# A change to a kernel

A Trainium2 kernel in Tile for eight cores. Each change is traced through the code before it is run; then its result is given, and at the end why.

## The inputs

From the reference program:

~~~python
kernel_name = 'mk_adaln_d1_jaxref_r8_e8062f'
~~~

The reference program's inputs, by name, type and shape, before any split over the cores:

~~~text
L0_attn_src: bfloat16 [4, 1024, 128]
L0_attn_ln1_g: bfloat16 [128]
L0_attn_ln1_b: bfloat16 [128]
L0_attn_ln2_g: bfloat16 [128]
L0_attn_ln2_b: bfloat16 [128]
L0_attn_W1: bfloat16 [128, 512]
L0_attn_b1: bfloat16 [512]
L0_attn_W2: bfloat16 [512, 128]
L0_attn_b2: bfloat16 [128]
L0_ffn_gate_w: bfloat16 [8, 128]
L0_ffn_w1: bfloat16 [8, 512, 128]
L0_ffn_b1: bfloat16 [8, 512]
L0_ffn_w2: bfloat16 [8, 128, 512]
L0_ffn_b2: bfloat16 [8, 128]
L0_ffn_sw1: bfloat16 [512, 128]
L0_ffn_sb1: bfloat16 [512]
L0_ffn_sw2: bfloat16 [128, 512]
L0_ffn_sb2: bfloat16 [128]
L0_c: bfloat16 [4, 128]
L0_wmod: bfloat16 [128, 768]
~~~

## The kernel

This version passes the check below.

~~~python
import numpy as np
import ml_dtypes
from concourse import bass, mybir
from concourse.libnrt import (
    PhysicalAddress,
    get_dma_mask_from_physical,
    logical_to_physical_core_id,
)
BF = mybir.dt.bfloat16
F32 = mybir.dt.float32
I32 = mybir.dt.int32
ACT = mybir.ActivationFunctionType
OP = mybir.AluOpType
AX = mybir.AxisListType
ET = mybir.EngineType
def input_shard_spec():
    return {
        "L0_attn_src": (("core_a", "core_b"), None, None),
        "L0_c": (("core_a", "core_b"), None),
    }
def _consts():
    ident = np.eye(128, dtype=np.float32)
    a = np.arange(128)[:, None]
    b = np.arange(64)[None, :]
    band = ((b <= a) & (a <= b + 64)).astype(np.float32)
    perm = np.zeros((2, 128, 128), np.float32)
    nsum = np.zeros((2, 128, 128), np.float32)
    for t in range(2):
        for gg in range(2):
            for r in range(32):
                perm[t, 32 * (2 * t + gg) + r, 64 * gg + r] = 1.0
            for i in range(4):
                head = 4 * (2 * t + gg) + i
                nsum[t, 8 * head : 8 * head + 8, 64 * gg + 32 + i] = -1.0
    mean = np.eye(128, dtype=np.float32)
    mean[127, :] = -1.0
    mean[:, 127] = 0.0
    wide = np.concatenate([ident, band, -1.0e30 * (1.0 - band), perm[0], perm[1], nsum[0], nsum[1], mean], axis=1)
    r = np.arange(128)
    cols = np.zeros((128, 12), np.float32)
    for gg in range(2):
        for i in range(4):
            q = r - 64 * gg
            cols[:, 4 * gg + i] = ((q >= 8 * i) & (q < 8 * i + 8)) | (q == 32 + i)
    q = r % 64
    cols[:, 8] = q < 32
    cols[:, 9] = (q >= 32) & (q < 36)
    cols[:, 10] = r < 127
    cols[:, 11] = r == 127
    par = np.zeros((2, 128, 10), np.float32)
    for h in range(2):
        t = 64 * np.arange(8)[None, :] + np.arange(128)[:, None]
        ok = (t >= 32) & (t < 544)
        if h == 1:
            ok |= t < 32
        else:
            ok |= t >= 544
        par[h, :, :8] = ok
        par[h, :, 8] = h
        par[h, :, 9] = 1 - h
    wide = np.concatenate([wide.astype(ml_dtypes.bfloat16), cols.view(ml_dtypes.bfloat16)], axis=1)
    return wide, par.reshape(256, 10)
def kernel(tc, ins, outs):
    nc = tc.nc
    V, S, G, T, Y = nc.vector, nc.scalar, nc.gpsimd, nc.tensor, nc.sync
    out = outs[0]
    wide_np, par_np = _consts()
    wide_d = nc.inline_tensor(wide_np, name="k_wide")
    par_d = nc.inline_tensor(par_np, name="k_par")
    x = ins["L0_attn_src"].rearrange("b s d -> (b s) d")
    pid = V.partition_id()
    hb = pid % 2
    with (
        tc.sbuf_pool(name="sb", bufs=1) as sb,
        tc.psum_pool(name="ps", bufs=1) as ps,
    ):
        BUFS = {"big": 2, "hd": 2, "o": 1, "y": 1, "tp0": 1, "tp1": 1}
        def bank(shape, tag, dt=F32):
            return ps.tile(shape, dt, name="ps_" + tag, tag=tag, bufs=BUFS[tag])
        def tp_tile(h, shape):
            return bank(shape, "tp%d" % h, BF)
        xm = sb.tile([128, 4, 128], BF, name="xm")
        xnh = sb.tile([128, 128], BF, name="xnh")
        ones = sb.tile([128, 128], BF, name="ones")
        xa = sb.tile([128, 8, 128], BF, name="xa")
        xh = sb.tile([64, 128], BF, name="xh")
        par2 = sb.tile([128, 2, 10], F32, name="par2")
        par = sb.tile([128, 10], F32, name="par")
        wide = sb.tile([128, 920], BF, name="wide")
        kc = sb.tile([128, 10], F32, name="kc")
        onec = sb.tile([128, 1], BF, name="onec")
        SEL = sb.tile([128, 2, 2, 128], BF, name="SEL")
        ccol = sb.tile([128, 1], BF, name="ccol")
        wmod = sb.tile([128, 768], BF, name="wmod")
        rst = sb.tile([128, 128], BF, name="rst")
        bz = sb.tile([128, 9, 512], BF, name="bz")
        zero = sb.tile([128, 512], BF, name="zero")
        b2a = sb.tile([128, 128], BF, name="b2a")
        b2r = sb.tile([128, 128], BF, name="b2r")
        g2b = sb.tile([128, 2, 128], BF, name="g2b")
        W1 = sb.tile([128, 512], BF, name="W1")
        W2 = sb.tile([128, 4, 128], BF, name="W2")
        w1T = sb.tile([128, 9, 512], BF, name="w1T")
        w2T = sb.tile([128, 4, 9, 128], BF, name="w2T")
        every = sb.tile([128, 7, 2, 2, 128], BF, name="every")
        G.memset(kc[:, 0:1], float(np.exp(-1.0)))
        G.memset(kc[:, 1:2], 1e-5)
        G.memset(kc[:, 2:4], -0.5)
        for k, v in enumerate((1.0, 0.0, 1.0, 0.0, 1.44, 0.09)):
            G.memset(kc[:, 4 + k : 5 + k], v)
        G.memset(onec[:], 1.0)
        G.memset(xnh[:], 0.0)
        for t_ in (b2a, b2r, rst):
            G.memset(t_[:], 0.0)
        V.memset(bz[:], 0.0)
        G.memset(zero[:], 0.0)
        G.memset(ones[:], 1.0)
        G.memset(SEL[:], 0.0)
        S.preload_act_table_set("natural_log_exp_and_others")
        def row(name):
            return ins[name].rearrange("(a d) -> a d", a=1)
        Y.dma_start(out=xa[:], in_=x.rearrange("(i p) d -> p i d", p=128))
        Y.dma_start(out=xh[:], in_=x[480:544, :])
        Y.dma_start(out=par2[:], in_=par_d.rearrange("(h p) n -> p h n", h=2))
        S.dma_start(out=ccol[:], in_=ins["L0_c"].rearrange("a (p o) -> p (a o)", o=1))
        S.dma_start(out=wmod[:], in_=ins["L0_wmod"][:, :])
        S.dma_start(out=wide[:], in_=wide_d[:, :])
        def load_w1(lo, hi):
            src = ins["L0_ffn_sw1"][:, :] if lo == 8 else ins["L0_ffn_w1"][lo:hi].rearrange("e f d -> (e f) d")
            Y.dma_start_transpose(out=w1T[:, lo:hi, :].rearrange("p e f -> p (e f)").unsqueeze(1), in_=src)
        def load_w2(lo, hi):
            src = ins["L0_ffn_sw2"][:, :] if lo == 8 else ins["L0_ffn_w2"][lo:hi].rearrange("e d f -> (e d) f")
            Y.dma_start_transpose(out=w2T[:, :, lo:hi, :].rearrange("p c e d -> p c (e d)"), in_=src)
        load_w1(8, 9)
        load_w1(0, 2)
        Y.dma_start(out=bz[127:128, 8, :], in_=row("L0_ffn_sb1"))
        Y.dma_start(out=bz[127:128, 0:8, :], in_=ins["L0_ffn_b1"].rearrange("(a e) f -> a e f", a=1))
        load_w2(8, 9)
        Y.dma_start(out=g2b[:, 0, :], in_=ins["L0_attn_ln2_g"][:].partition_broadcast(128))
        Y.dma_start(out=g2b[:, 1, :], in_=ins["L0_attn_ln2_b"][:].partition_broadcast(128))
        Y.dma_start(out=b2a[0:8, :], in_=ins["L0_ffn_b2"][:, :])
        Y.dma_start(out=b2a[8:9, :], in_=row("L0_ffn_sb2"))
        Y.dma_start(out=b2r[0:1, :], in_=row("L0_attn_b2"))
        Y.dma_start(out=rst[0:1, :], in_=row("L0_attn_ln1_g"))
        Y.dma_start(out=rst[1:2, :], in_=row("L0_attn_ln1_b"))
        Y.dma_start(out=rst[2:10, :], in_=ins["L0_ffn_gate_w"][:, :])
        Y.dma_start(out=rst[10:14, :], in_=ins["L0_attn_b1"].rearrange("(c p) -> c p", p=128))
        Y.dma_start(out=W1[:], in_=ins["L0_attn_W1"][:, :])
        Y.dma_start(out=W2[:], in_=ins["L0_attn_W2"].rearrange("(c p) d -> p c d", p=128))
        load_w2(0, 2)
        load_w1(2, 8)
        load_w2(2, 8)
        cols = wide[:, 896:920].bitcast(F32)
        mean = wide[:, 768:896]
        ident = wide[:, 0:128]
        band = wide[:, 128:192]
        negb = wide[:, 192:256]
        perm = [wide[:, 256:384], wide[:, 384:512]]
        nsum = [wide[:, 512:640], wide[:, 640:768]]
        def rstd(out_, var):
            S.activation(out=out_, in_=var, func=ACT.Ln, bias=kc[0 : out_.shape[0], 1:2])
            S.activation(out=out_, in_=out_, func=ACT.Exp, scale=-0.5)
        def stats(mv, src, name):
            p = src.shape[0]
            st = sb.tile([128, 6], F32, name=name)
            V.bn_stats(out=st[0:p, :], in_=src)
            V.bn_aggr(out=mv, in_=st[0:p, :])
        th = sb.tile([128, 1], F32, name="th")
        sil = sb.tile([128, 3], BF, name="sil")
        mv1 = sb.tile([128, 5, 2], F32, name="mv1")
        rs1 = sb.tile([128, 5], F32, name="rs1")
        nm1 = sb.tile([128, 5], F32, name="nm1")
        st1 = sb.tile([128, 5, 6], F32, name="st1")
        xn = sb.tile([128, 4, 128], BF, name="xn")
        cs = sb.tile([128, 4], F32, name="cs")
        halo = sb.tile([128, 2, 2], F32, name="halo")
        lim = sb.tile([128, 2], F32, name="lim")
        okb = sb.tile([128, 2], BF, name="okb")
        oki = sb.tile([1, 1], I32, name="oki")
        hT = [sb.tile([128, 320], BF, name="hT%d" % h) for h in range(2)]
        sq = [sb.tile([128, 256], BF, name="sq%d" % h) for h in range(2)]
        rows = sb.tile([128, 2, 128], F32, name="rows")
        arow = sb.tile([128, 2, 128], F32, name="arow")
        G.tensor_tensor(out=th[:], in0=kc[:, 0:1], in1=ccol[:], op=OP.pow)
        def warm(n, w=512, tag="hd"):
            wp = bank([128, 512], tag)
            for _ in range(n):
                T.matmul(wp[:, 0:w], lhsT=zero[:, 0:128], rhs=zero[:, 0:w], start=True, stop=True)
        with tc.manual_schedule(engines={ET.DVE, ET.Activation, ET.PE}):
            V.memset(mv1[:, 4, :], 1.0)
            V.tensor_copy(out=xm[:], in_=xa[:, bass.ds(hb * 4, 4), :])
            V.bn_stats(out=st1[:, 0, :], in_=xm[:, 0, :])
            V.bn_stats(out=st1[:, 1, :], in_=xm[:, 1, :])
            V.tensor_scalar(out=th[:], in0=th[:], scalar1=1.0, scalar2=None, op0=OP.add)
            V.bn_stats(out=st1[0:64, 4, :], in_=xh[:])
            V.reciprocal(out=th[:], in_=th[:])
            V.bn_stats(out=st1[:, 2, :], in_=xm[:, 2, :])
            V.tensor_tensor(out=sil[:, 0:1], in0=ccol[:], in1=th[:], op=OP.mult)
            V.tensor_tensor(out=th[:], in0=ccol[:], in1=th[:], op=OP.mult)
            V.bn_stats(out=st1[:, 3, :], in_=xm[:, 3, :])
            V.tensor_tensor(out=th[:], in0=th[:], in1=sil[:, 0:1], op=OP.subtract)
            V.bn_aggr(out=mv1[:, 0, :], in_=st1[:, 0, :])
            V.bn_aggr(out=mv1[:, 1, :], in_=st1[:, 1, :])
            V.tensor_copy(out=sil[:, 1:2], in_=th[:])
            V.bn_aggr(out=mv1[0:64, 4, :], in_=st1[0:64, 4, :])
            V.bn_aggr(out=mv1[:, 2, :], in_=st1[:, 2, :])
            V.tensor_tensor(out=sil[:, 2:3], in0=th[:], in1=sil[:, 1:2], op=OP.subtract)
            V.bn_aggr(out=mv1[:, 3, :], in_=st1[:, 3, :])
            rstd(rs1[:], mv1[:, :, 1])
            modp = bank([128, 4], "o")
            for k, src in enumerate((1, 0, 4, 3)):
                for q in range(3):
                    T.matmul(modp[:, k : k + 1], lhsT=wmod[:, 128 * src : 128 * src + 128], rhs=sil[:, q : q + 1], start=(q == 0), stop=(q == 2))
            V.tensor_copy(out=par[:], in_=par2[:, bass.ds(hb, 1), :].rearrange("p a n -> p (a n)"))
            V.scalar_tensor_tensor(out=nm1[:], in0=mv1[:, :, 0], scalar=-1.0, in1=rs1[:], op0=OP.mult, op1=OP.mult)
            V.tensor_scalar(out=xn[:, 0, :], in0=xm[:, 0, :], scalar1=mv1[:, 0, 0:1], scalar2=rs1[:, 0:1], op0=OP.subtract, op1=OP.mult)
            V.tensor_scalar(out=xn[:, 1, :], in0=xm[:, 1, :], scalar1=mv1[:, 1, 0:1], scalar2=rs1[:, 1:2], op0=OP.subtract, op1=OP.mult)
            for i in (2, 3):
                S.activation(out=xn[:, i, :], in_=xm[:, i, :], func=ACT.Identity, scale=rs1[:, i : i + 1], bias=nm1[:, i : i + 1])
            V.tensor_tensor(out=cs[:], in0=modp[:], in1=kc[:, 4:8], op=OP.add)
            V.tensor_scalar(out=xnh[0:64, :], in0=xh[:], scalar1=mv1[0:64, 4, 0:1], scalar2=rs1[0:64, 4:5], op0=OP.subtract, op1=OP.mult)
            V.tensor_tensor(out=lim[:], in0=cs[:, 0:2], in1=cs[:, 0:2], op=OP.mult)
            V.tensor_tensor(out=okb[:], in0=lim[:], in1=kc[:, 8:10], op=OP.is_le)
            Mx = sb.tile([128, 128], BF, name="Mx")
            G.tensor_scalar(out=Mx[:], in0=mean, scalar1=cs[:, 2:3], scalar2=None, op0=OP.mult)
            G.tensor_copy(out=Mx[:, 127:128], in_=cs[:, 3:4])
            for s_ in range(2):
                V.tensor_scalar(out=halo[:, s_, :], in0=cs[:, 0:2], scalar1=par[:, 8 + s_ : 9 + s_], scalar2=None, op0=OP.mult)
            okp = bank([128, 1], "y")
            tp = tp_tile(0, [128, 640])
            tph = tp[:, 512:640]
            for i in range(2):
                T.transpose(tp[:, 128 * i : 128 * i + 128], xn[:, i, :], ident)
            T.transpose(tph, xnh[:], ident)
            T.transpose(tp[:, 256:384], xn[:, 2, :], ident)
            T.matmul(okp[:], lhsT=okb[:, 0:1].to_broadcast([128, 128]), rhs=onec[:], start=True, stop=False)
            T.matmul(okp[:], lhsT=okb[:, 1:2].to_broadcast([128, 128]), rhs=onec[:], start=False, stop=True)
            T.transpose(tp[:, 384:512], xn[:, 3, :], ident)
            warm(2)
            tphs = tph[:, bass.ds(32 - hb * 32, 32)]
            V.tensor_copy(out=oki[:], in_=okp[0:1, :])
            V.tensor_scalar(out=hT[0][:, 32:320], in0=tp[:, 0:288], scalar1=cs[:, 0:1], scalar2=cs[:, 1:2], op0=OP.mult, op1=OP.add)
            V.tensor_scalar(out=hT[0][:, 0:32], in0=tphs, scalar1=halo[:, 0, 0:1], scalar2=halo[:, 0, 1:2], op0=OP.mult, op1=OP.add)
            V.tensor_tensor(out=sq[0][:], in0=hT[0][:, 32:288], in1=hT[0][:, 32:288], op=OP.mult)
            S.activation(out=sq[1][:], in_=tp[:, 256:512], func=ACT.Square, scale=cs[:, 0:1], bias=cs[:, 1:2])
            S.activation(out=hT[1][:, 0:288], in_=tp[:, 224:512], func=ACT.Identity, scale=cs[:, 0:1], bias=cs[:, 1:2])
            ops0 = [bank([128, 320], "big") for _ in range(2)]
            for t in range(2):
                T.matmul(ops0[t][:], lhsT=perm[t], rhs=hT[0][:], start=True, stop=False)
            warm(1, 256)
        def fold(e, tag):
            wp = bank([128, 512], tag)
            T.matmul(wp[:], lhsT=Mx[:], rhs=w1T[:, e, :], start=True, stop=True)
            return wp
        def fold2(e, tag):
            wp = bank([128, 512], tag)
            T.matmul(wp[:], lhsT=ident, rhs=bz[:, e, :], start=True, stop=False)
            T.matmul(wp[:], lhsT=Mx[:], rhs=w1T[:, e, :], start=False, stop=True)
            return wp
        def folded2(e, wp):
            S.copy(out=w1T[:, e, :], in_=wp[:])
        def folded(e, wp):
            V.tensor_tensor(out=w1T[:, e, :], in0=wp[:], in1=bz[:, e, :], op=OP.add)
        okr = nc.values_load(oki[0:1, 0:1], engines=[ET.PE, ET.DVE, ET.Pool], min_val=0, max_val=256)
        with tc.If(okr < 256):
            hm = sb.tile([128, 16], F32, name="hm")
            V.tensor_reduce(out=hm[:], in_=ident.rearrange("p (h d) -> p h d", d=8), axis=AX.X, op=OP.add)
            neg = sb.tile([128, 192], F32, name="neg")
            G.memset(neg[:], 0.0)
            G.affine_select(out=neg[:], in_=neg[:], pattern=[[1, 192]], compare_op=OP.is_ge, fill=-3.0e38, base=0, channel_multiplier=-1)
            G.affine_select(out=neg[:], in_=neg[:], pattern=[[-1, 192]], compare_op=OP.is_ge, fill=-3.0e38, base=64, channel_multiplier=1)
            for h in range(2):
                for i in range(2):
                    mx = sb.tile([128, 16], F32, name="mx", tag="mx", bufs=2)
                    for hd in range(16):
                        hq = sb.tile([128, 128], BF, name="hq", tag="hq", bufs=2)
                        V.tensor_scalar(out=hq[:], in0=hT[h][:, 32 + 128 * i : 160 + 128 * i], scalar1=hm[:, hd : hd + 1], scalar2=None, op0=OP.mult)
                        sc = bank([128, 192], "hd")
                        T.matmul(sc[:], lhsT=hq[:], rhs=hT[h][:, 128 * i : 128 * i + 192], start=True, stop=True)
                        sm = sb.tile([128, 192], F32, name="sm", tag="sm", bufs=2)
                        V.tensor_tensor(out=sm[:], in0=sc[:], in1=neg[:], op=OP.add)
                        V.tensor_reduce(out=mx[:, hd : hd + 1], in_=sm[:], axis=AX.X, op=OP.max)
                    mf = sb.tile([128, 16, 8], BF, name="mf", tag="mf", bufs=2)
                    V.memset(mf[:], 0.0)
                    V.tensor_copy(out=mf[:, :, 0], in_=mx[:])
                    mt = tp_tile(1, [128, 128])
                    T.transpose(mt[:], mf[:].rearrange("p h d -> p (h d)"), ident)
                    V.tensor_copy(out=sq[h][:, 128 * i : 128 * i + 128], in_=mt[:])
        mv2 = [sb.tile([128, 2, 2], F32, name="mv2%d" % h) for h in range(2)]
        KA = [sb.tile([128, 2, 320], BF, name="KA%d" % h) for h in range(2)]
        QR = [sb.tile([128, 2, 256], BF, name="QR%d" % h) for h in range(2)]
        QX = [sb.tile([128, 2, 8, 256], BF, name="QX%d" % h) for h in range(2)]
        VW = [sb.tile([128, 4, 16, 9], BF, name="VW%d" % h) for h in range(2)]
        def keys(h, t, src):
            S.activation(out=KA[h][:, t, :], in_=src[:], func=ACT.Identity, scale=cols[:, 8:9], bias=cols[:, 9:10])
        def expand(h, i):
            if h == 0 and i == 7:
                S.activation(out=QX[h][:, :, i, :], in_=QR[h][:], func=ACT.Identity, scale=cols[:, i : i + 1])
            else:
                V.tensor_scalar(out=QX[h][:, :, i, :], in0=QR[h][:], scalar1=cols[:, i : i + 1], scalar2=None, op0=OP.mult)
        def values_t(h):
            tpv = tp_tile(1 - h, [128, 4, 128])
            for j in range(4):
                T.transpose(tpv[:, j, :], hT[h][:, 64 * j : 64 * j + 128], ident)
            return tpv
        def values(h, tpv):
            V.tensor_copy(out=VW[h][:, :, :, 0:8], in_=tpv[:].rearrange("p j (h d) -> p j h d", d=8))
            G.tensor_copy(out=VW[h][:, :, :, 8], in_=par[:, 4 * h : 4 * h + 4].unsqueeze(2).to_broadcast([128, 4, 16]))
        def score(h, u):
            j, t = divmod(u, 2)
            big = bank([128, 8, 64], "hd" if (h, u) in ((0, 3), (0, 5), (0, 7), (1, 2)) else "big")
            pe_mask = True
            T.matmul(big[:], lhsT=KA[h][:, t, 64 * j : 64 * j + 128], rhs=QX[h][:, t, :, 64 * j : 64 * j + 64], start=True, stop=not pe_mask)
            P2 = sb.tile([128, 8, 64], BF, name="P2", tag="P2", bufs=6)
            if pe_mask:
                T.matmul(big[:], lhsT=ident, rhs=negb.unsqueeze(1).to_broadcast([128, 8, 64]), start=False, stop=True)
                S.activation(out=P2[:], in_=big[:], func=ACT.Exp)
            else:
                P = sb.tile([128, 8, 64], BF, name="P", tag="P", bufs=3)
                S.activation(out=P[:], in_=big[:], func=ACT.Exp)
                V.tensor_tensor(out=P2[:], in0=P[:], in1=band.unsqueeze(1).to_broadcast([128, 8, 64]), op=OP.mult)
            return P2
        def weigh(h, u, P2, oT):
            j, t = divmod(u, 2)
            for i in range(4):
                pr = 4 * t + i
                T.matmul(
                    oT[:, j % 2, pr, :],
                    lhsT=P2[:, 2 * i : 2 * i + 2, :].rearrange("p a q -> p (a q)"),
                    rhs=VW[h][:, j, 2 * pr : 2 * pr + 2, :].rearrange("p a d -> p (a d)"),
                    start=True, stop=True,
                )
        def normalise(h, ti, oT):
            n = normal(h, ti, oT)
            next(n)
            return next(n)
        def normal(h, ti, oT):
            rden = sb.tile([128, 2, 8, 2], F32, name="rden%d%d" % (h, ti))
            att = sb.tile([128, 2, 8, 2, 8], BF, name="att%d%d" % (h, ti))
            o5 = oT[:].rearrange("p w a (b d) -> p w a b d", d=9)
            V.reciprocal(out=rden[:], in_=o5[:, :, :, :, 8])
            yield
            for w in range(2):
                V.tensor_tensor(out=att[:, w], in0=o5[:, w, :, :, 0:8], in1=rden[:, w].unsqueeze(3).to_broadcast([128, 8, 2, 8]), op=OP.mult)
            yield att
        def merge(h, ti, att, y1):
            T.matmul(y1[:, ti, :], lhsT=hT[h][:, 32 + 128 * ti : 160 + 128 * ti], rhs=ident, start=True, stop=False)
            for hp in range(2):
                dst = y1[:, ti, :].rearrange("p (a b d) -> p a b d", b=2, d=8)[:, :, hp, :]
                for w in range(2):
                    T.matmul(dst, lhsT=SEL[:, w, hp, :], rhs=att[:, w, :, hp, :], start=False, stop=(w == 1 and hp == 1))
            if h == 0:
                stats(mv2[h][:, ti, :], y1[:, ti, :], "st2%d%d" % (h, ti))
        def rstd2(out_, mv, name):
            if name.endswith("0"):
                return rstd(out_, mv[:, :, 1])
            ve = sb.tile([128, 2], F32, name=name)
            G.tensor_scalar(out=ve[:], in0=mv[:, :, 1], scalar1=1e-5, scalar2=None, op0=OP.add)
            G.tensor_tensor(out=out_, in0=ve[:], in1=kc[:, 2:4], op=OP.pow)
        acc = [sb.tile([128, 2, 128], F32, name="acc%d" % h) for h in range(2)]
        xT = [sb.tile([128, 256], BF, name="xT%d" % h) for h in range(2)]
        h4T = [sb.tile([128, 256], BF, name="h4T%d" % h) for h in range(2)]
        def chain(h, y1):
            rs2 = sb.tile([128, 2], F32, name="rs2%d" % h)
            rstd2(rs2[:], mv2[h], "ve2%d" % h)
            xn2 = sb.tile([128, 2, 128], BF, name="xn2%d" % h)
            yield
            tp2 = tp_tile(1, [128, 2, 128])
            for i in range(2):
                V.tensor_scalar(out=xn2[:, i, :], in0=y1[:, i, :], scalar1=mv2[h][:, i, 0:1], scalar2=rs2[:, i : i + 1], op0=OP.subtract, op1=OP.mult)
            yield
            for i in range(2):
                T.transpose(tp2[:, i, :], xn2[:, i, :], ident)
            x1T = sb.tile([128, 256], BF, name="x1T%d" % h)
            yield
            V.tensor_scalar(out=x1T[:], in0=tp2[:].rearrange("p i n -> p (i n)"), scalar1=RT[:, 0:1], scalar2=RT[:, 1:2], op0=OP.mult, op1=OP.add)
            f1 = sb.tile([128, 4, 256], BF, name="f1%d" % h)
            yield
            fb = [bank([128, 2, 256], ("hd", "tp1")[c2]) for c2 in range(2)]
            for c in (2, 0, 3, 1):
                T.matmul(fb[c // 2][:, c % 2, :], lhsT=W1[:, 128 * c : 128 * c + 128], rhs=x1T[:], start=True, stop=True)
            yield
            for c in (2, 3):
                S.activation(out=f1[:, c, :], in_=fb[1][:, c % 2, :], func=ACT.Relu, bias=BT[:, c : c + 1])
            for c in (0, 1):
                V.tensor_scalar(out=f1[:, c, :], in0=fb[0][:, c, :], scalar1=BT[:, c : c + 1], scalar2=0.0, op0=OP.add, op1=OP.max)
            yield
            y2 = bank([128, 2, 128], "hd")
            mv3 = sb.tile([128, 2, 2], F32, name="mv3%d" % h)
            st3 = sb.tile([128, 2, 6], F32, name="st3%d" % h)
            rs3 = sb.tile([128, 2], F32, name="rs3%d" % h)
            T.matmul(y2[:], lhsT=ones[:], rhs=b2r[:].unsqueeze(1).to_broadcast([128, 2, 128]), start=True, stop=False)
            for i in range(2):
                T.matmul(y2[:, i, :], lhsT=x1T[:, 128 * i : 128 * i + 128], rhs=ident, start=False, stop=False)
                for c in range(4):
                    T.matmul(y2[:, i, :], lhsT=f1[:, c, 128 * i : 128 * i + 128], rhs=W2[:, c, :], start=False, stop=(i == 1 and c == 3))
            yield
            for i in range(2):
                V.bn_stats(out=st3[:, i, :], in_=y2[:, i, :])
            for i in range(2):
                V.bn_aggr(out=mv3[:, i, :], in_=st3[:, i, :])
            rstd2(rs3[:], mv3, "ve3%d" % h)
            yn = sb.tile([128, 2, 128], F32, name="yn%d" % h)
            mv4 = sb.tile([128, 2, 2], F32, name="mv4%d" % h)
            st4 = sb.tile([128, 2, 6], F32, name="st4%d" % h)
            rs4 = sb.tile([128, 2], F32, name="rs4%d" % h)
            yield
            for i in range(2):
                V.scalar_tensor_tensor(out=yn[:, i, :], in0=y2[:, i, :], scalar=mv3[:, i, 0:1], in1=Grow[:], op0=OP.subtract, op1=OP.mult)
            yield
            for i in range(2):
                V.scalar_tensor_tensor(out=acc[h][:, i, :], in0=yn[:, i, :], scalar=rs3[:, i : i + 1], in1=xB[:, 2 * h + i, :], op0=OP.mult, op1=OP.add)
            for i in range(2):
                V.bn_stats(out=st4[:, i, :], in_=acc[h][:, i, :])
            for i in range(2):
                V.bn_aggr(out=mv4[:, i, :], in_=st4[:, i, :])
            rstd2(rs4[:], mv4, "ve4%d" % h)
            xn4 = sb.tile([128, 2, 128], BF, name="xn4%d" % h)
            yield
            tp4 = tp_tile(1, [128, 2, 128])
            for i in range(2):
                V.tensor_scalar(out=xn4[:, i, :], in0=acc[h][:, i, :], scalar1=mv4[:, i, 0:1], scalar2=rs4[:, i : i + 1], op0=OP.subtract, op1=OP.mult)
            yield
            for i in range(2):
                T.transpose(tp4[:, i, :], xn4[:, i, :], ident)
            yield
            V.tensor_scalar(out=xT[h][:], in0=tp4[:].rearrange("p i n -> p (i n)"), scalar1=cols[:, 10:11], scalar2=cols[:, 11:12], op0=OP.mult, op1=OP.add)
            V.tensor_scalar(out=h4T[h][:], in0=tp4[:].rearrange("p i n -> p (i n)"), scalar1=cs[:, 2:3], scalar2=cs[:, 3:4], op0=OP.mult, op1=OP.add)
        WE = [sb.tile([128, 2, 9], F32, name="we%d" % h) for h in range(2)]
        WET = [sb.tile([128, 2, 128], BF, name="weT%d" % h) for h in range(2)]
        WEB = [sb.tile([128, 2, 128], BF, name="web%d" % h) for h in range(2)]
        for h in range(2):
            G.memset(WEB[h][:], 0.0)
        def gate(h):
            we, weT = WE[h], WET[h]
            gp = bank([128, 2, 8], "tp0")
            for i in range(2):
                T.matmul(gp[:, i, :], lhsT=h4T[h][:, 128 * i : 128 * i + 128], rhs=gwT[:], start=True, stop=True)
            lg = sb.tile([128, 2, 8], F32, name="lg%d" % h)
            m8 = sb.tile([128, 2, 8], F32, name="m8%d" % h)
            ex = sb.tile([128, 2, 8], F32, name="ex%d" % h)
            en = sb.tile([128, 2, 8], F32, name="en%d" % h)
            den = sb.tile([128, 2], F32, name="den%d" % h)
            lr = sb.tile([128, 2, 8], F32, name="lr%d" % h)
            web = WEB[h]
            yield
            V.tensor_copy(out=lg[:], in_=gp[:])
            for i in range(2):
                V.max(out=m8[:, i, :], in_=lg[:, i, :])
            yield
            V.tensor_tensor(out=ex[:], in0=lg[:], in1=m8[:, :, 0:1].to_broadcast([128, 2, 8]), op=OP.subtract)
            S.activation(out=ex[:], in_=ex[:], func=ACT.Tanh, scale=0.5)
            V.memset(m8[:, :, 2:8], 3.0e38)
            for i in range(2):
                V.match_replace(out=lr[:, i, :], in_to_replace=m8[:, i, :], in_values=lg[:, i, :], imm_value=-3.0e38)
            yield
            V.memset(we[:, :, 8:9], 1.0)
            V.tensor_tensor(out=lr[:], in0=lr[:], in1=lg[:], op=OP.not_equal)
            yield
            V.tensor_scalar(out=en[:], in0=ex[:], scalar1=-1.0, scalar2=1.0, op0=OP.mult, op1=OP.add)
            yield
            V.reciprocal(out=en[:], in_=en[:])
            yield
            V.scalar_tensor_tensor(out=ex[:], in0=ex[:], scalar=1.0, in1=en[:], op0=OP.add, op1=OP.mult)
            yield
            V.tensor_reduce(out=den[:], in_=ex[:], axis=AX.X, op=OP.add)
            yield
            V.reciprocal(out=den[:], in_=den[:])
            yield
            V.tensor_tensor(out=ex[:], in0=ex[:], in1=den[:].unsqueeze(2).to_broadcast([128, 2, 8]), op=OP.mult)
            yield
            V.tensor_tensor(out=we[:, :, 0:8], in0=ex[:], in1=lr[:], op=OP.mult)
            V.tensor_copy(out=web[:, :, 0:9], in_=we[:])
            yield
            tpw = tp_tile(0, [128, 2, 128])
            for i in range(2):
                T.transpose(tpw[:, i, :], web[:, i, :], ident)
            yield
            V.tensor_copy(out=weT[:], in_=tpw[:])
        fin = [sb.tile([128, 2, 128], BF, name="fin%d" % h) for h in range(2)]
        order = [0, 1, 2, 8, 3, 4, 5, 6, 7]
        hids, counts = {}, {"y": 0, "h": 0}
        def hidden(h, e, part):
            if h == 0:
                if part == 0:
                    hids[h, e] = sb.tile([128, 4, 256], BF, name="hid", tag="hid", bufs=4)
                hid = hids[h, e]
                hd = bank([128, 2, 256], "big")
                for u in range(2):
                    c = 2 * part + u
                    T.matmul(hd[:, u, :], lhsT=w1T[:, e, 128 * c : 128 * c + 128], rhs=xT[0][:], start=True, stop=True)
                S.activation(out=hid[:, 2 * part : 2 * part + 2, :], in_=hd[:], func=ACT.Gelu)
            else:
                hid = hids[h, e, part] = sb.tile([128, 4, 128], BF, name="hidb", tag="hidb", bufs=8)
                hd = bank([128, 4, 128], ("big", "hd")[counts["h"] // 2 % 2])
                counts["h"] += 1
                for c in range(4):
                    T.matmul(hd[:, c, :], lhsT=w1T[:, e, 128 * c : 128 * c + 128], rhs=xT[1][:, 128 * part : 128 * part + 128], start=True, stop=True)
                S.activation(out=hid[:], in_=hd[:], func=ACT.Gelu)
        yps = {}
        def project(h, e, i):
            if h == 0:
                if i == 0:
                    yps[e] = bank([128, 2, 128], ("o", "y")[counts["y"] % 2])
                    counts["y"] += 1
                dst, hid = yps[e][:, i, :], hids[h, e][:, :, 128 * i : 128 * i + 128]
            else:
                yb = bank([128, 128], ("o", "y", "tp1")[counts["y"] % 3])
                counts["y"] += 1
                dst, hid = yb[:], hids[h, e, i][:]
            for c in range(4):
                T.matmul(dst, lhsT=hid[:, c, :], rhs=w2T[:, c, e, :], start=(c == 0), stop=(c == 3 and e != 8))
            if e == 8:
                T.matmul(dst, lhsT=WET[h][:, i, :], rhs=b2a[:], start=False, stop=True)
            return lambda: V.scalar_tensor_tensor(
                out=(fin if e == order[-1] else acc)[h][:, i, :], in0=dst, scalar=WE[h][:, i, e : e + 1], in1=acc[h][:, i, :], op0=OP.mult, op1=OP.add
            )
        def y1_tile():
            return bank([128, 2, 128], "hd")
        with tc.manual_schedule(engines={ET.DVE, ET.Activation, ET.PE}):
            for t in range(2):
                T.matmul(ops0[t][:, 32:288], lhsT=nsum[t], rhs=sq[0][:], start=False, stop=True)
            for t in range(2):
                S.copy(out=QR[0][:, t, :], in_=ops0[t][:, 32:288])
            tpvA = values_t(0)
            rowp = bank([128, 2, 128], "y")
            for k, src in enumerate((2, 5)):
                for q in range(3):
                    T.matmul(rowp[:, k, :], lhsT=sil[:, q : q + 1].to_broadcast([128, 128]), rhs=wmod[:, 128 * src : 128 * src + 128], start=(q == 0), stop=(q == 2))
            for t in range(2):
                keys(0, t, ops0[t])
            for i in range(8):
                expand(0, i)
            S.copy(out=rows[:], in_=rowp[:])
            S.activation(out=arow[:], in_=rowp[:], func=ACT.Abs)
            g1 = sb.tile([128, 2, 128], F32, name="g1")
            gbr = sb.tile([128, 128], BF, name="gbr")
            G.tensor_scalar(out=arow[:], in0=arow[:], scalar1=0.25, scalar2=None, op0=OP.max)
            G.tensor_scalar(out=g1[:], in0=rows[:], scalar1=0.0, scalar2=2.0, op0=OP.is_ge, op1=OP.mult)
            G.tensor_scalar(out=g1[:], in0=g1[:], scalar1=-1.0, scalar2=None, op0=OP.add)
            G.tensor_tensor(out=g1[:], in0=g1[:], in1=arow[:], op=OP.mult)
            G.tensor_copy(out=gbr[:], in_=g1[:, 1, :])
            for w in range(2):
                for hp in range(2):
                    G.tensor_copy(out=SEL[64 * hp : 64 * hp + 64, w, hp, 64 * w : 64 * w + 64], in_=wide[64 * hp : 64 * hp + 64, 64 * hp : 64 * hp + 64])
            Grow = sb.tile([128, 128], BF, name="Grow")
            Brow = sb.tile([128, 128], F32, name="Brow")
            G.tensor_tensor(out=Grow[:], in0=g1[:, 0, :], in1=g2b[:, 0, :], op=OP.mult)
            G.tensor_tensor(out=Brow[:], in0=g1[:, 0, :], in1=g2b[:, 1, :], op=OP.mult)
            xB = sb.tile([128, 4, 128], F32, name="xB")
            G.tensor_tensor(out=xB[:], in0=xm[:], in1=Brow[:].unsqueeze(1).to_broadcast([128, 4, 128]), op=OP.add)
            G.tensor_tensor(out=b2a[:], in0=b2a[:], in1=g1[:, 1, :], op=OP.mult)
            for e in (8, 0, 1, 2, 3, 4, 5, 6, 7):
                G.tensor_tensor(out=w2T[:, :, e, :], in0=w2T[:, :, e, :], in1=gbr[:].unsqueeze(1).to_broadcast([128, 4, 128]), op=OP.mult)
            values(0, tpvA)
            w8 = fold(8, "hd")
            w0 = fold(0, "hd")
            p, q = {}, {}
            p[0] = score(0, 0)
            V.tensor_scalar(out=hT[1][:, 288:320], in0=tphs, scalar1=halo[:, 1, 0:1], scalar2=halo[:, 1, 1:2], op0=OP.mult, op1=OP.add)
            p[1] = score(0, 1)
            ops1 = []
            for t in range(2):
                ops1.append(bank([128, 320], ("tp0", "y")[t]))
                T.matmul(ops1[t][:], lhsT=perm[t], rhs=hT[1][:], start=True, stop=False)
                T.matmul(ops1[t][:, 32:288], lhsT=nsum[t], rhs=sq[1][:], start=False, stop=True)
                V.tensor_copy(out=QR[1][:, t, :], in_=ops1[t][:, 32:288])
            folded(8, w8)
            folded(0, w0)
            p[2] = score(0, 2)
            oT0 = bank([128, 2, 8, 18], "o")
            weigh(0, 0, p[0], oT0)
            keys(1, 0, ops1[0])
            p[3] = score(0, 3)
            weigh(0, 1, p[1], oT0)
            tpb = tp_tile(1, [128, 128])
            T.transpose(tpb[:], rst[:], ident)
            RT = sb.tile([128, 2], F32, name="RT")
            BT = sb.tile([128, 4], F32, name="BT")
            gwT = sb.tile([128, 8], BF, name="gwT")
            for i in range(4):
                expand(1, i)
            p[4] = score(0, 4)
            weigh(0, 2, p[2], oT0)
            tpvB = values_t(1)
            keys(1, 1, ops1[1])
            p[5] = score(0, 5)
            weigh(0, 3, p[3], oT0)
            for i in range(4, 8):
                expand(1, i)
            V.tensor_copy(out=RT[:], in_=tpb[:, 0:2])
            V.tensor_copy(out=gwT[:], in_=tpb[:, 2:10])
            V.tensor_copy(out=BT[:], in_=tpb[:, 10:14])
            att0 = normalise(0, 0, oT0)
            p[6] = score(0, 6)
            oT1 = bank([128, 2, 8, 18], "y")
            weigh(0, 4, p[4], oT1)
            p[7] = score(0, 7)
            weigh(0, 5, p[5], oT1)
            y1A = y1_tile()
            merge(0, 0, att0, y1A)
            w1 = fold(1, "tp1")
            weigh(0, 6, p[6], oT1)
            weigh(0, 7, p[7], oT1)
            q[0] = score(1, 0)
            q[1] = score(1, 1)
            q[2] = score(1, 2)
            att1 = normalise(0, 1, oT1)
            values(1, tpvB)
            folded(1, w1)
            merge(0, 1, att1, y1A)
            w5 = fold2(5, "tp1")
            rs2 = sb.tile([128, 2], F32, name="rs20")
            rstd(rs2[:], mv2[0][:, :, 1])
            folded2(5, w5)
            w2 = fold(2, "hd")
            q[3] = score(1, 3)
            xn2 = sb.tile([128, 2, 128], BF, name="xn20")
            tp2 = tp_tile(0, [128, 2, 128])
            for i in range(2):
                V.tensor_scalar(out=xn2[:, i, :], in0=y1A[:, i, :], scalar1=mv2[0][:, i, 0:1], scalar2=rs2[:, i : i + 1], op0=OP.subtract, op1=OP.mult)
            for i in range(2):
                T.transpose(tp2[:, i, :], xn2[:, i, :], ident)
            x1T = sb.tile([128, 256], BF, name="x1T0")
            V.tensor_scalar(out=x1T[:], in0=tp2[:].rearrange("p i n -> p (i n)"), scalar1=RT[:, 0:1], scalar2=RT[:, 1:2], op0=OP.mult, op1=OP.add)
            q[4] = score(1, 4)
            oT = bank([128, 2, 8, 18], "o")
            for u in range(4):
                weigh(1, u, q[u], oT)
            f1 = sb.tile([128, 4, 256], BF, name="f10")
            fb = [bank([128, 2, 256], ("y", "tp1")[c2]) for c2 in range(2)]
            for c in (2, 0, 3, 1):
                T.matmul(fb[c // 2][:, c % 2, :], lhsT=W1[:, 128 * c : 128 * c + 128], rhs=x1T[:], start=True, stop=True)
            folded(2, w2)
            w6 = fold2(6, "hd")
            for c in (2, 3):
                S.activation(out=f1[:, c, :], in_=fb[1][:, c % 2, :], func=ACT.Relu, bias=BT[:, c : c + 1])
            for c in (0, 1):
                V.tensor_scalar(out=f1[:, c, :], in0=fb[0][:, c, :], scalar1=BT[:, c : c + 1], scalar2=0.0, op0=OP.add, op1=OP.max)
            att0 = normalise(1, 0, oT)
            folded2(6, w6)
            y2 = bank([128, 2, 128], "tp0")
            T.matmul(y2[:], lhsT=ones[:], rhs=b2r[:].unsqueeze(1).to_broadcast([128, 2, 128]), start=True, stop=False)
            for i in range(2):
                T.matmul(y2[:, i, :], lhsT=x1T[:, 128 * i : 128 * i + 128], rhs=ident, start=False, stop=False)
            mv3 = sb.tile([128, 2, 2], F32, name="mv30")
            rs3 = sb.tile([128, 2], F32, name="rs30")
            for i in range(2):
                for c in (0, 2, 1, 3):
                    T.matmul(y2[:, i, :], lhsT=f1[:, c, 128 * i : 128 * i + 128], rhs=W2[:, c, :], start=False, stop=(i == 1 and c == 3))
            q[5] = score(1, 5)
            w3 = fold2(3, "tp1")
            st3 = sb.tile([128, 2, 6], F32, name="st30")
            for i in range(2):
                V.bn_stats(out=st3[:, i, :], in_=y2[:, i, :])
            for i in range(2):
                V.bn_aggr(out=mv3[:, i, :], in_=st3[:, i, :])
            rstd(rs3[:], mv3[:, :, 1])
            folded2(3, w3)
            q[6] = score(1, 6)
            oT = bank([128, 2, 8, 18], "o")
            weigh(1, 4, q[4], oT)
            q[7] = score(1, 7)
            weigh(1, 5, q[5], oT)
            w7 = fold2(7, "y")
            yn = sb.tile([128, 2, 128], F32, name="yn0")
            mv4 = sb.tile([128, 2, 2], F32, name="mv40")
            st4 = sb.tile([128, 2, 6], F32, name="st40")
            rs4 = sb.tile([128, 2], F32, name="rs40")
            for i in range(2):
                V.scalar_tensor_tensor(out=yn[:, i, :], in0=y2[:, i, :], scalar=mv3[:, i, 0:1], in1=Grow[:], op0=OP.subtract, op1=OP.mult)
            for i in range(2):
                V.scalar_tensor_tensor(out=acc[0][:, i, :], in0=yn[:, i, :], scalar=rs3[:, i : i + 1], in1=xB[:, i, :], op0=OP.mult, op1=OP.add)
            for i in range(2):
                V.bn_stats(out=st4[:, i, :], in_=acc[0][:, i, :])
            for i in range(2):
                V.bn_aggr(out=mv4[:, i, :], in_=st4[:, i, :])
            rstd(rs4[:], mv4[:, :, 1])
            folded2(7, w7)
            dum = sb.tile([128, 2], F32, name="dum")
            S.activation(out=dum[:], in_=rs4[:], func=ACT.Gelu)
            weigh(1, 6, q[6], oT)
            weigh(1, 7, q[7], oT)
            y1B = y1_tile()
            merge(1, 0, att0, y1B)
            w4 = fold(4, "tp1")
            warm(3)
            nb = normal(1, 1, oT)
            next(nb)
            xn4 = sb.tile([128, 2, 128], BF, name="xn40")
            tp4 = tp_tile(0, [128, 2, 128])
            for i in range(2):
                V.tensor_scalar(out=xn4[:, i, :], in0=acc[0][:, i, :], scalar1=mv4[:, i, 0:1], scalar2=rs4[:, i : i + 1], op0=OP.subtract, op1=OP.mult)
                T.transpose(tp4[:, i, :], xn4[:, i, :], ident)
            att1 = next(nb)
            st2 = sb.tile([128, 2, 6], F32, name="st21")
            V.bn_stats(out=st2[:, 0, :], in_=y1B[:, 0, :])
            merge(1, 1, att1, y1B)
            V.tensor_scalar(out=xT[0][:], in0=tp4[:].rearrange("p i n -> p (i n)"), scalar1=cols[:, 10:11], scalar2=cols[:, 11:12], op0=OP.mult, op1=OP.add)
            V.tensor_scalar(out=h4T[0][:], in0=tp4[:].rearrange("p i n -> p (i n)"), scalar1=cs[:, 2:3], scalar2=cs[:, 3:4], op0=OP.mult, op1=OP.add)
            acts = []
            def accumulate(n):
                for _ in range(n):
                    acts.pop(0)()
            ga_, cb_ = gate(0), chain(1, y1B)
            units = [(e, i) for i in range(2) for e in order]
            def step(g):
                next(g, None)
            def h(k, part):
                hidden(0, order[k], part)
            def p(k, part):
                acts.append(project(0, order[k], part))
            def hb(*ks):
                for k in ks:
                    hidden(1, *units[k])
            h(0, 0)
            h(0, 1)
            V.bn_stats(out=st2[:, 1, :], in_=y1B[:, 1, :])
            for i in range(2):
                V.bn_aggr(out=mv2[1][:, i, :], in_=st2[:, i, :])
            step(cb_)
            step(ga_)
            step(ga_)
            h(1, 0)
            step(ga_)
            step(ga_)
            h(1, 1)
            folded(4, w4)
            for _ in range(3):
                step(ga_)
            p(0, 0)
            h(2, 0)
            p(0, 1)
            h(2, 1)
            step(cb_)
            p(1, 0)
            h(3, 0)
            step(ga_)
            step(cb_)
            step(ga_)
            step(ga_)
            step(cb_)
            p(1, 1)
            h(3, 1)
            step(ga_)
            step(cb_)
            accumulate(2)
            step(ga_)
            step(cb_)
            h(4, 0)
            step(ga_)
            accumulate(2)
            p(2, 0)
            h(4, 1)
            p(2, 1)
            step(cb_)
            h(5, 0)
            p(3, 0)
            accumulate(2)
            h(5, 1)
            p(3, 1)
            step(cb_)
            step(cb_)
            h(6, 0)
            accumulate(2)
            p(4, 0)
            h(6, 1)
            p(4, 1)
            step(cb_)
            h(7, 0)
            p(5, 0)
            accumulate(2)
            h(7, 1)
            p(5, 1)
            step(cb_)
            h(8, 0)
            h(8, 1)
            p(6, 0)
            p(6, 1)
            step(cb_)
            step(cb_)
            gb_ = gate(1)
            hb(0)
            step(gb_)
            accumulate(2)
            step(gb_)
            hb(1)
            step(gb_)
            p(7, 0)
            p(7, 1)
            step(gb_)
            accumulate(1)
            step(gb_)
            accumulate(1)
            step(gb_)
            hb(2)
            step(gb_)
            hb(3)
            step(gb_)
            accumulate(1)
            step(gb_)
            p(8, 0)
            p(8, 1)
            step(gb_)
            accumulate(1)
            step(gb_)
            hb(4, 5)
            counts["y"] = 1
            acts.append(project(1, *units[0]))
            step(gb_)
            accumulate(1)
            step(gb_)
            accumulate(1)
            done = 1
            for k in range(6, len(units) + 1):
                if k < len(units):
                    hb(k)
                for _ in range(2 if k - done > 2 else 1):
                    while len(acts) > 1:
                        acts.pop(0)()
                    acts.append(project(1, *units[done]))
                    done += 1
            while done < len(units):
                acts.append(project(1, *units[done]))
                acts.pop(0)()
                done += 1
            for f in acts:
                f()
        def dest(lo, hi, h, i):
            return out.rearrange("b (r h i p) d -> p (b r) h i d", r=2, h=2, p=128)[:, lo:hi, h, i, :]
        for h in range(2):
            for i in range(2):
                S.dma_start(out=dest(0, 1, h, i), in_=fin[h][:, i : i + 1, :])
        G.tensor_copy(out=every[0:1, 0, 0, 0, 0:2], in_=h4T[0][0:1, 0:2])
        with tc.collective(replica_groups=[list(range(8))], shared_outs=[every[:]], sems=3) as cc:
            for arm in tc.SwitchCoreId([ET.Pool, ET.SP], n=256):
                rank = arm.logical % 8
                par_ = arm.node_id_4 & 1
                base = arm.logical - rank
                phys = [logical_to_physical_core_id(base + r, par_, trn_type="TRN2") for r in range(8)]
                masks = [get_dma_mask_from_physical(phys[r], phys[0]) for r in range(8)]
                root = PhysicalAddress.from_phys(phys[0], node_id=arm.node_id_4)
                if rank == 0:
                    cc.wait_entry_barrier(synchronizes=[every[:]])
                inc = sum(bin(m).count("1") for m in masks[1:])
                for k, (h, tiles) in enumerate(((0, (0, 1)), (1, (0,)), (1, (1,)))):
                    ii = slice(tiles[0], tiles[-1] + 1)
                    if rank:
                        cc.remote_dma(
                            every[:, rank - 1, h, ii, :], fin[h][:, ii, :], remote_sem=cc.sems[k],
                            pid=root.pnc, routing_id=root.rid, dma_engine_mask=masks[rank],
                        )
                    else:
                        cc.wait_inc(cc.sems[k], inc, acquire=[every[:]])
                        for i in tiles:
                            Y.dma_start(out=dest(1, 8, h, i), in_=every[:, :, h, i, :])
~~~

## The check

Each version is built for the chip and then run in the instruction-level simulator with its race detector on. The run must end, and the outputs must be finite and agree with the reference within bounds. A version can fail by a data race, a semaphore race, a deadlock, NaN or inf, wrong values, a read of memory that it has not written, or a refusal by the build. The simulator fills memory that was never written with NaN and refuses most reads of bytes that still belong to an earlier tile. Tile gives a tile its slot at its first write; tiles of one tag take their slots in the order in which the code first writes them, while other ready work may be reordered; a deadlock over slots is found when the kernel is built.

## Change 1, to the kernel above

~~~diff
--- before.py
+++ after.py
@@ -683,8 +683,9 @@
             weigh(1, 7, q[7], oT)
             y1B = y1_tile()
             merge(1, 0, att0, y1B)
-            w4 = fold(4, "tp1")
-            warm(3)
+            w4 = fold2(4, "tp1")
+            folded2(4, w4)
+            warm(2)
             nb = normal(1, 1, oT)
             next(nb)
             xn4 = sb.tile([128, 2, 128], BF, name="xn40")
@@ -725,86 +726,88 @@
             step(ga_)
             step(ga_)
             h(1, 1)
-            folded(4, w4)
-            for _ in range(3):
-                step(ga_)
+            step(cb_)
+            step(ga_)
+            step(ga_)
             p(0, 0)
+            step(ga_)
             h(2, 0)
+            step(cb_)
             p(0, 1)
+            step(ga_)
             h(2, 1)
             step(cb_)
+            step(ga_)
             p(1, 0)
+            step(ga_)
             h(3, 0)
-            step(ga_)
-            step(cb_)
-            step(ga_)
-            step(ga_)
-            step(cb_)
+            step(cb_)
+            step(ga_)
+            step(cb_)
+            step(ga_)
             p(1, 1)
             h(3, 1)
             step(ga_)
-            step(cb_)
             accumulate(2)
             step(ga_)
-            step(cb_)
             h(4, 0)
-            step(ga_)
             accumulate(2)
             p(2, 0)
             h(4, 1)
+            step(cb_)
             p(2, 1)
             step(cb_)
             h(5, 0)
             p(3, 0)
-            accumulate(2)
+            step(cb_)
             h(5, 1)
             p(3, 1)
-            step(cb_)
+            accumulate(2)
             step(cb_)
             h(6, 0)
             accumulate(2)
             p(4, 0)
             h(6, 1)
             p(4, 1)
-            step(cb_)
             h(7, 0)
+            step(cb_)
             p(5, 0)
             accumulate(2)
             h(7, 1)
             p(5, 1)
             step(cb_)
+            step(cb_)
             h(8, 0)
             h(8, 1)
             p(6, 0)
-            p(6, 1)
-            step(cb_)
-            step(cb_)
             gb_ = gate(1)
             hb(0)
             step(gb_)
             accumulate(2)
+            p(6, 1)
             step(gb_)
             hb(1)
             step(gb_)
             p(7, 0)
+            accumulate(1)
+            step(gb_)
             p(7, 1)
-            step(gb_)
             accumulate(1)
             step(gb_)
+            step(gb_)
+            hb(2)
+            step(gb_)
             accumulate(1)
             step(gb_)
-            hb(2)
-            step(gb_)
             hb(3)
+            p(8, 0)
             step(gb_)
             accumulate(1)
-            step(gb_)
-            p(8, 0)
             p(8, 1)
             step(gb_)
-            accumulate(1)
-            step(gb_)
-            hb(4, 5)
+            hb(4)
+            step(gb_)
+            hb(5)
             counts["y"] = 1
             acts.append(project(1, *units[0]))
             step(gb_)
@@ -831,7 +834,7 @@
         for h in range(2):
             for i in range(2):
                 S.dma_start(out=dest(0, 1, h, i), in_=fin[h][:, i : i + 1, :])
-        G.tensor_copy(out=every[0:1, 0, 0, 0, 0:2], in_=h4T[0][0:1, 0:2])
+        G.tensor_copy(out=every[0:1, 0, 0, 0, 0:2], in_=h4T[1][0:1, 0:2])
         with tc.collective(replica_groups=[list(range(8))], shared_outs=[every[:]], sems=3) as cc:
             for arm in tc.SwitchCoreId([ET.Pool, ET.SP], n=256):
                 rank = arm.logical % 8
~~~

### Trace

1. The hunks, in order.
 - Fold of expert 4: `w4 = fold(4, "tp1")` becomes `fold2(4, "tp1")` plus `folded2(4, w4)`; `warm(3)` becomes `warm(2)`. Touches tag `tp1` (1 slot), `bz[:, 4]`, `w1T[:, 4]`, the Activation queue and tag `hd` (2 slots).
 - The hidden/project schedule: `folded(4, w4)` leaves, and the `step(ga_)`, `step(cb_)`, `accumulate` calls move. Touches `tp0`, `tp1`, `hd`, `o`, `y`, `WE[0]`, `WET[0]`, `acc`.
 - The `gate(1)` part: `p(6, 1)`, `p(8, 0)`, `hb(2)`, `hb(4)`, `hb(5)` and steps of `gb_` move.
 - The Pool copy into `every` reads `h4T[1]` instead of `h4T[0]`.

2. Does the new fold give the same weights? `fold` wrote `Mx.T @ w1T[:, 4]`, and DVE added `bz[:, 4]`. `fold2` issues `lhsT=ident, rhs=bz[:, e, :]` with `start=True` over all 512 columns, then the Mx product with `start=False, stop=True`. Per the Trainium skill's PSUM page, the first matmul clears the bank's bits and overwrites, and the second adds where the bits are set. Both cover all 512 columns. `bz` is bf16 and zeroed by `V.memset(bz[:], 0.0)`, with row 127 loaded by DMA, so an identity product carries it exactly. [128, 512] fp32 is one bank of 2 KiB. The value is equal up to an fp32 rounding.

3. Is the new evacuation legal and in time? `S.copy(out=w1T[:, e, :], in_=wp[:])` has ScalarE read fp32 PSUM and write bf16 SBUF, which is allowed. It stands after the `dum` Gelu; the table-set page says copy is in every set, so no wrong table applies. Its first consumer is `hidden(0, 4, ...)`: `order` is [0, 1, 2, 8, 3, 4, ...], so that is `h(5, 0)`, much later. Overwriting `w1T[:, 4]` after the fold read it is a tracked WAR on the same tile.

4. Could `tp1` form a cycle? Sequence of first writes: w3 (emptied by `folded2(3, w3)`), w4, then chain(1)'s tp2, fb[1], tp4, then `project(1)`. The w4 reader is now the very next line, on Activation, and waits only on PE work above it. `warm(2)` takes an `hd` slot after y1B, and two slots exist; w2 and w6 were read by `folded(2, w2)` and `folded2(6, w6)`. One matmul fewer on a bank nobody reads changes no value.

5. Chain segments, counted. `chain` has 13: 1 rs2, 2 xn2, 3 transposes, 4 x1T, 5 fb matmuls, 6 relu, 7 y2, 8 st3/rs3, 9 yn, 10 acc/rs4, 11 xn4, 12 transposes, 13 xT/h4T. New positions: cb1 before `h(1, 0)`; cb2 after `h(1, 1)`; cb3 after `h(2, 0)`; cb4 after `h(2, 1)`; cb5 and cb6 after `h(3, 0)`; cb7 after `h(4, 1)`; cb8 after `p(2, 1)`; cb9 after `p(3, 0)`; cb10 after `p(3, 1)` and its accumulate; cb11 after `h(7, 0)`; cb12 and cb13 after `p(5, 1)`. Thirteen, so `xT[1]` and `h4T[1]` are emitted before `gate(1)` and `hb(0)`.

6. Slots of the chain. tp2's first write is cb3, after w4's copy. fb[1] first writes at cb5; tp2's last read is cb4. tp4 first writes at cb12; fb[1]'s last read is cb6 on Activation. In `hd`: y1B is last read at cb2, the warm bank has no reader, fb[0] is written at cb5 and read at cb6, y2 is written at cb7 and last read at cb9. Each reader precedes the write that reuses its slot, so in-order DVE, Activation and PE cannot block one another here.

7. Gate 0, counted. `gate` has 13 segments. ga1 to ga4 come before `h(1, 1)`; ga5, ga6 before `p(0, 0)`; ga7, ga8, ga9, ga10 follow one by one; ga11, ga12 sit around cb6; ga13 is after `h(3, 1)`. One further `step(ga_)` follows `accumulate(2)`: fourteen calls against thirteen segments. Does it raise? `next(g, None)` returns None at exhaustion, and the generator has no fourteenth body, so it does nothing.

8. Is any weight read early? `we[:, :, 0:8]` is written at ga11, `weT` at ga13. The first `accumulate(2)` comes after ga13. `p(3, ...)`, where e is 8 and `WET[0]` is read, comes later still. In `tp0`, gp is read at ga2 before tpw's first write at ga12, and tpw is read at ga13 before gate 1's gp.

9. `o` and `y` for h=0, with two `project` results per tile. Before p(2, 0): four accumulates, freeing k=0 and k=1. After `p(3, 1)`: k=2 is popped, then k=3 after `h(6, 0)`, before p(4, 0) in `o` and p(5, 0) in `y`. After p(5, 0): k=4 popped, before p(6, 0) in `o`. The removed `accumulate(2)` between p(3, 0) and `h(5, 1)` therefore only moved behind p(3, 1), and every reuse still has its reads above it.

10. The tail. At `accumulate(2)` after gb1, `acts` holds p5, p5, p6(0), so both p5 entries go before p(7, 0) takes `y`. Then p6(0) and p6(1) are popped singly, before p(8, 0) takes `o`. p7(0) and p7(1) are popped before `project(1, *units[0])`, whose `counts["y"] = 1` selects `y`. That leaves p8(0), p8(1) and the new project; the two last `accumulate(1)` calls pop the p8 pair. The next projects use `tp1` (tp4 read at cb13) and then `o` (p8 popped). Nothing pops an empty list.

11. Gate 1 count: gb1, 2, 3, 4 (after p(7, 0)'s accumulate), 5, 6, 7 (after `hb(2)`), 8, 9 (after p(8, 0)), 10, 11 (between `hb(4)` and `hb(5)`), 12, 13. Thirteen. `WE[1]` is complete at gb11, and its first reader is the accumulate of `project(1, ...)` in the loop. `WET[1]` is written at gb13, before unit 3 (e=8) is projected.

12. SBUF rotation. `hid` has 4 buffers: h(4, 0) needs p(0, 1), h(5, 0) needs p(1, 1), h(6, 0) needs p(2, 1), h(7, 0) needs p(3, 1), h(8, 0) needs p(4, 1). All are above. `hidb` has 8, and only `hb(0)` to `hb(5)` precede the unchanged loop. Their banks go big, big, hd, hd, big, big; Gelu empties each, and y2 left `hd` at cb9.

13. The Pool copy: can reading `h4T[1]` create a cycle or race? It is bf16 SBUF to bf16 SBUF on partition 0, legal for Pool. `h4T[1]` is fully written at cb13. cb13 needs Pool's pow results for rs2, rs3 and rs4, which feed it by data and so must precede the copy on Pool; nothing in `gate(1)` uses Pool. Could root's local write to `every[0:1, 0, 0, 0, 0:2]` land after rank 1's remote data? `every` is in `shared_outs`, the copy precedes the collective in the code, and root runs `cc.wait_entry_barrier(synchronizes=[every[:]])`. The later copy can only postpone readiness. The sends need `fin`, which comes after `h4T[1]` anyway. The inner workings of the barrier are left out, but the copy's place before it is unchanged.

14. Weighing. No slot is reused above its last reader, both generators finish before their consumers, and the bias still enters expert 4 once because `folded(4, w4)` was removed together with the switch to `fold2`. The riskiest new access is the copy from `h4T[1]`, closed by cb13 standing before `gate(1)`, so above the copy, and by `shared_outs=[every[:]]` with the copy standing before the collective. The forecast is a pass.

Verdict before the run: it passes the check (chance of passing: 93 in 100).

### Result

The version passed the check.

## Why change 1 passed

A near version deadlocked:

~~~text
concourse.bass_interp.DeadlockException: Deadlock detected!
Tile ps_tp1_1227 (needed by I-1243, InstMatmult from kernel.py::373) is waiting for a slot of tag 'tp1' of pool 'ps' (bufs=1); all of that tag's slots are held by ps_tp1_1156.
If the tiles on a line above must be live at the same time, raise bufs= for their tag or give some of them another tag.
Core 0, ins I-1244, InstMatmult from kernel.py::373 deadlocked waiting for instruction I-1243, InstMatmult from kernel.py::373 to start in instruction I-1244
Core 0, ins I-1246, InstMatmult from kernel.py::512 deadlocked waiting for instruction I-1244, InstMatmult from kernel.py::373 to start in instruction I-1246
[cut]
~~~

From that version to this one:

~~~diff
--- before.py
+++ after.py
@@ -684,6 +684,7 @@
             y1B = y1_tile()
             merge(1, 0, att0, y1B)
-            w4 = fold(4, "tp1")
-            warm(3)
+            w4 = fold2(4, "tp1")
+            folded2(4, w4)
+            warm(2)
             nb = normal(1, 1, oT)
             next(nb)
@@ -745,5 +746,4 @@
             step(cb_)
             step(ga_)
-            folded(4, w4)
             p(1, 1)
             h(3, 1)
~~~

The place most likely to break is tag `tp1`, which has one slot (`"tp1": 1`). `w4` takes it, and the next first writes of that tag are chain(1)'s `tp2` and then `fb[1]`. In this block DVE, Activation and PE each keep the written order, so the reader of `w4` must not stand, in its own queue, behind work that waits on the first of those writes.

Here `folded2(4, w4)` follows `w4 = fold2(4, "tp1")` at once. Its `S.copy` on Activation waits only on the two fold matmuls and on Activation work written above it, so the slot is free long before chain(1)'s third segment transposes into `tp2`.

The near version kept `w4 = fold(4, "tp1")` and left `folded(4, w4)` after the second `step(ga_)` following `h(3, 0)`, just above `p(1, 1)`. By then six chain steps had been issued, so the transposes into `tp2` stood above it. The message reports this: a `tp1` tile needed by an `InstMatmult` waits while another tile holds the only slot. Counted in the printed kernel, `kernel.py::373` is `T.transpose(tp2[:, i, :], xn2[:, i, :], ident)` in `chain`, so the waiter is `tp2`; the holder is `w4`, the tile of that tag first written just before it. The blocked `kernel.py::512` is the matmul of `project`, which `p(0, 1)` issues right after those transposes. PE stops at the transposes; DVE stops at the `x1T` read of `tp2`, which precedes `folded(4, w4)` on DVE, so the release never comes.

On a chip. No chip run of this version is shown, and a pass in the simulator leaves that open.

The trace in hindsight. The forecast was right. Step 4 decided it, with step 6: the reader of `w4` is the next line, on Activation, and `tp2` is first written only at the third chain step. Recounted: 13 chain segments, 13 gate segments, 14 `step(ga_)` calls, 13 chain calls; these agree. 

One slip is harmless: step 11 calls the accumulate in the loop the first reader of `WE[1]`, but gb11 itself already copies `we` into `web`. The pass settles the doubt about slots and the `every` copy in the simulator; step 13 rested partly on the unseen inner workings of the barrier.

To carry over. When steps of a generator are moved earlier in a manually scheduled block, check that the last reader of each tile of a one-slot PSUM tag does not stand, in its own engine's queue, behind anything that waits on the next first write of that tag.
